# A change to a kernel

A Trainium2 kernel in raw Bass. Each change is traced through the code before it is run; then its result is given, and at the end why.

## The inputs

The reference program's inputs, by name, type and shape:

~~~text
L0_attn_x: float32 [4, 2048, 256]
L0_attn_in_proj_w: float32 [256, 768]
L0_attn_in_proj_b: float32 [768]
L0_attn_out_proj_w: float32 [256, 256]
L0_attn_out_proj_b: float32 [256]
L0_attn_freqs: float32 [2, 3]
L0_attn_mlp_w1: float32 [2, 7, 64]
L0_attn_mlp_b1: float32 [2, 64]
L0_attn_mlp_w2: float32 [2, 64, 64]
L0_attn_mlp_b2: float32 [2, 64]
L0_attn_mlp_w3: float32 [2, 64, 256]
L0_attn_mlp_b3: float32 [2, 256]
L0_attn_decay: float32 [2, 256]
L0_attn_conv_w: float32 [2, 3, 1, 256]
L0_attn_conv_b: float32 [2, 256]
L0_attn_gate_w: float32 [2, 256, 256]
L0_attn_gate_b: float32 [2, 256]
L0_ffn_fast_b: float32 [16, 16]
L0_ffn_w_fc: float32 [1024, 256]
L0_ffn_w_proj: float32 [256, 1024]
L0_ffn_u: float32 [1024, 16]
L0_ffn_v: float32 [16, 256]
L0_ffn_gate: float32 []
~~~

## The kernel

This version passes the check below. Parts that the changes do not touch are left out, as marked.

~~~python
from contextlib import ExitStack
import concourse.bass as bass
from concourse import mybir
F32 = mybir.dt.float32
F32R = mybir.dt.float32r
I32 = mybir.dt.int32
ALU = mybir.AluOpType
ACT = mybir.ActivationFunctionType
AX = mybir.AxisListType
P = 128
B, L, D = 4, 2048, 256
KT = D // P
HID, RANK = 1024, 16
HT = HID // P
ORDERS, FO, EMB = 2, 64, 3
CH = 512
TT = CH // P
CPB = L // CH
NCH = B * CPB
NA = L // P
COLS = B * NA
PADDED = P - 1 + L
NEAR = 3
MID_FROM = (NEAR - 1) * P + 1
FAR_FROM = NEAR * P + 1
FARS = (NA - NEAR - 1) // NEAR
GC = 8
TC = 2
TILES = GC // TC
GROUPS = ORDERS * D // GC
GPI = D // GC // (NCH // ORDERS)
ITERS = NCH // ORDERS
# ... lines 33 to 38 stand in the diff
    with ExitStack() as ctx:
        def sb(name, shape, dt=F32):
            return ctx.enter_context(nc.sbuf_tensor(name, shape, dt))
        def sem(name):
            return ctx.enter_context(nc.semaphore(name))
        Vf = V[:, :, :, :].rearrange("p c n a -> p (c n a)")
# ... lines 45 to 70 stand in the diff
        zpad = sb("zpad", [P, 4, P - 1])
        ones = sb("ones", [P, P])
        win_f = sb("win_f", [P, KT, 3 * D])
        gw_f = sb("gw_f", [P, ORDERS * KT, D])
        us = sb("us", [P, HT, RANK])
        vs = sb("vs", [RANK, D])
        fbT = sb("fbT", [RANK, RANK])
        gcol = sb("gcol", [P, 1])
        uT = sb("uT", [RANK, HID])
        m1 = sb("m1", [RANK, D])
        fsc = sb("fsc", [P, HT])
        fth = sb("fth", [P, 2 * HT])
        psc = sb("psc", [P, KT])
        pth = sb("pth", [P, 2 * KT])
        diag = sb("diag", [P, KT, P])
        weff_hi = sb("weff_hi", [P, KT, HID], F32R)
        weff_lo = sb("weff_lo", [P, KT, HID], F32R)
        projT = sb("projT", [P, HT, D], F32R)
# ... lines 89 to 105 stand in the diff
        stored = sem("stored")
        ctx.enter_context(nc.allow_non_contiguous_dma(reason="a few small vectors, one value a partition"))
        block = ctx.enter_context(nc.Block())
        @block.sync
# ... lines 110 to 136 stand in the diff
            for w in range(4):
                sp.wait_ge(h_ready, w + 1)
                at = 0 if w < KT else P - 1
                load(filters[w * P:(w + 1) * P, at:at + L], hT[:, w, :], stored)
            sp.wait_ge(weff_hi_ready, 1)
            load(fc_hi, weff_hi[:, :, :].bitcast(F32), stored)
            sp.wait_ge(weff_lo_ready, 1)
            load(fc_lo, weff_lo[:, :, :].bitcast(F32), stored)
# ... lines 145 to 161 stand in the diff
            def link(ins):
# ... lines 163 to 190 stand in the diff
                link(dve.tensor_scalar(th[:, m:2 * m], sc[:, :], -0.5, None, ALU.mult))
                for i in range(m):
                    last = dve.tensor_scalar(tern[:, i, :], nat[:, i, :], th[:, m + i:m + i + 1], None, ALU.is_lt)
                link(last)
# ... lines 195 to 315 stand in the diff
    eng.sem_inc(passed, 1)
def split_mm(pe, out, w, x, start, stop, **more):
    pe.matmul(out, w[0], x[0], start=start, stop=False, **more)
    pe.matmul(out, w[1], x[0], start=False, stop=False, **more)
    return pe.matmul(out, w[0], x[1], start=False, stop=stop, **more)
def project_stage(nc, x, xnT_hbm, gc2_hbm, in_b, conv_w, conv_b, gate_b, ident, bv_row, V, GC1, Win, Wgate, eps, half):
    with ExitStack() as ctx:
        def sb(name, shape, dt=F32):
            return ctx.enter_context(nc.sbuf_tensor(name, shape, dt))
        def sem(name):
            return ctx.enter_context(nc.semaphore(name))
        xt = [sb(f"xt{i}", [P, TT, D]) for i in range(2)]
        norms = sb("norms", [P, TT, 11])
        stats, mv, ve, rs, nt = norms[:, :, 0:6], norms[:, :, 6:8], norms[:, :, 8], norms[:, :, 9], norms[:, :, 10]
        xn = [sb("xn_hi", [P, KT, CH], F32R), sb("xn_lo", [P, KT, CH], F32R)]
        ctrl = [sb(f"ctrl{i}", [P, 4, CH + 2]) for i in range(2)]
        xc = sb("xc", [P, 4, CH])
        xcs = [[sb(f"xc_{part}{o}", [P, KT, CH], F32R) for part in ("hi", "lo")] for o in range(ORDERS)]
        table = sb("table", [P, 1])
# ... lines 335 to 337 left out
        pn = ctx.enter_context(nc.psum_tensor("pn", [P, TT, D], F32))
# ... lines 339 to 341 left out
        x_loaded = [sem(f"x_loaded{i}") for i in range(2)]
# ... lines 343 to 361 left out
        ctx.enter_context(nc.allow_non_contiguous_dma(reason="a few small vectors, one value a partition"))
        block = ctx.enter_context(nc.Block())
        def steps(eng, step):
            step(-1, -1)
            step(0, 0)
            with eng.Fori(0, (NCH - 4) // 4) as m:
                batch_of[eng.engine] = m
                for j in range(4):
                    step(m * 4 + (j + 1), 1 + j)
            for s in range(NCH - 3, NCH + 1):
                step(s, s)
        batch_of = {}
        def batch(eng, s, s0):
            return s // CPB if isinstance(s, int) else batch_of[eng.engine] + s0 // CPB
        def tapped(buffer, c, k):
            at = 2 - k if c < KT else k
            return buffer[:, c, at:at + CH]
        def has(s0):
# ... lines 380 to 385 stand in the diff
                for k in range(3):
                    sp.dma_start(kw[:, cs, k], conv_w[o, k, 0, :].rearrange("(c p) -> p c", p=P)).then_inc(bias_in, 16)
# ... lines 388 to 398 stand in the diff
                    wait_alone(sp, xT_mm, s + 2, sp_passed)
                    load_x(s + 3, s0 + 3)
                if ahead:
                    for part, done in ((0, xn_hi_done), (1, xn_split)):
                        wait_alone(sp, done, s + 2, sp_passed)
                        sp.dma_start(xnT_hbm[part, bass.ds(s + 1, 1)].rearrange("c p k t -> (c p) k t"),
                                     xn[part][:, :, :].bitcast(F32)).then_inc(xn_saved[part], 16)
                if back:
                    wait_alone(sp, gc_done, 4 * s + 4, sp_passed)
                    sp.dma_start(gc2_hbm[bass.ds(s - 1, 1)].rearrange("c p k t -> (c p) k t"), xc[:, KT:2 * KT, :]).then_inc(gc2_saved, 16)
            steps(sp, step)
            for part in range(2):
                sp.wait_ge(xn_saved[part], 16 * NCH)
            sp.wait_ge(gc2_saved, 16 * NCH + 16)
        @block.gpsimd
        def _(pool):
            def rstd(c, first=False):
                r = 6 * c
                pool.wait_ge(aggr_done, 4 * c + 4)
                if not first:
                    pool.wait_ge(xn_ready, c)
                pool.tensor_tensor(ve, mv[:, :, 1], eps[:, :], ALU.add).then_inc(rstd_step, 1)
                pool.wait_ge(rstd_step, r + 1)
                pool.tensor_tensor(rs, ve, half[:, :], ALU.pow).then_inc(rstd_step, 1)
                pool.wait_ge(rstd_step, r + 2)
                pool.tensor_tensor(nt, rs, rs, ALU.mult).then_inc(rstd_step, 1)
                pool.wait_ge(rstd_step, r + 3)
                pool.tensor_tensor(nt, nt, ve, ALU.mult).then_inc(rstd_step, 1)
                wait_alone(pool, rstd_step, r + 4, pool_passed)
                pool.tensor_scalar(nt, nt, -0.5, 1.5, ALU.mult, ALU.add).then_inc(rstd_step, 1)
                pool.wait_ge(rstd_step, r + 5)
                pool.tensor_tensor(rs, rs, nt, ALU.mult).then_inc(rstd_step, 1)
            def step(s, s0):
# ... lines 432 to 434 left out
                if back:
                    for c in (1, 3):
                        pool.wait_ge(xc_hi_done, 4 * s - 4 + c + 1)
                        pool.tensor_tensor(xcs[c // KT][1][:, c % KT, :], xc[:, c, :], xcs[c // KT][0][:, c % KT, :].bitcast(F32),
                                           ALU.subtract).then_inc(xc_split_pool, 1)
# ... lines 440 to 442 left out
        def _(dve):
# ... lines 444 to 446 left out
            def statistics(c, c0):
                dve.wait_ge(x_loaded[c0 % 2], (c - c0 % 2) * 8 + 16)
                for i in range(TT):
                    dve.bn_stats(stats[:, i, :], xt[c0 % 2][:, i, :]).then_inc(stat_done, 1)
                for i in range(TT):
                    wait_alone(dve, stat_done, 4 * c + i + 1, dve_passed)
                    dve.bn_aggr(mv[:, i, :], stats[:, i, :]).then_inc(aggr_done, 1)
            def normalise(c, c0):
                dve.wait_ge(rstd_step, 6 * c + 6)
                buf = xt[c0 % 2]
                for i in range(TT):
                    last = dve.tensor_scalar(buf[:, i, :], buf[:, i, :], mv[:, i, 0:1], rs[:, i:i + 1], ALU.subtract, ALU.mult)
                last.then_inc(xn_ready, 1)
            def step(s, s0):
                front, ahead, back = has(s0)
                par, k = s0 % 2, s0 % 4
                def halo(o):
                    cs = slice(KT * o, KT * o + KT)
# ... lines 465 to 476 left out
                def tap(o, k_, before, done):
                    for c in range(KT * o, KT * o + KT):
                        dve.wait_ge(before, 4 * s - 4 + c + 1)
                        dve.scalar_tensor_tensor(out=xc[:, c, :], in0=tapped(ctrl[1 - par], c, k_), scalar=kw[:, c, k_:k_ + 1],
                                                 in1=xc[:, c, :], op0=ALU.mult, op1=ALU.add).then_inc(done, 1)
                def low(c):
                    dve.wait_ge(xc_hi_done, 4 * s - 4 + c + 1)
                    dve.tensor_tensor(xcs[c // KT][1][:, c % KT, :], xc[:, c, :], xcs[c // KT][0][:, c % KT, :].bitcast(F32),
                                      ALU.subtract).then_inc(xc_split_dve, 1)
                def gated(c):
                    dve.wait_ge(gate_done, 4 * s - 4 + c + 1)
                    dve.tensor_tensor(xc[:, c, :], pc[:, c, :], xc[:, c, :], ALU.mult).then_inc(gc_done, 1)
# ... lines 489 to 502 left out
                if front:
                    dve.wait_ge(v_mm, s + 1)
                    dve.tensor_tensor(V[:, :, bass.ds(batch(dve, s, s0), 1), TT * k:TT * k + TT].rearrange("p c n a -> p c (n a)"),
                                      pn[:, :, :].rearrange("p i c -> p c i"),
                                      bv_row[:, :].unsqueeze(2).broadcast_to([P, D, TT]), ALU.add).then_inc(v_stored, 1)
# ... lines 508 to 510 left out
                if ahead:
# ... lines 512 to 514 left out
                    dve.tensor_tensor(xn[1][:, :, :], pT[:, :, :], xn[0][:, :, :].bitcast(F32), ALU.subtract).then_inc(xn_split, 1)
# ... lines 516 to 524 left out
        def _(act):
            act.activation(table[:, :], eps[:, 0:1], ACT.Sigmoid)
            act.wait_ge(bias_in, 16 * 11)
            def step(s, s0):
                front, ahead, back = has(s0)
                par = s0 % 2
                def controls(o):
                    if s0 >= 1 and o == 0:
                        act.wait_ge(xc_ready, 4 * s)
                    for c in range(KT * o, KT * o + KT):
                        act.wait_ge(ctrl_mm, 4 * s + c + 1)
                        act.activation(ctrl[par][:, c, 1:CH + 1], pc[:, c, ::-1] if c < KT else pc[:, c, :], ACT.Identity, bias=cb[:, c:c + 1]).then_inc(ctrl_copied, 1)
                def first_tap(o):
# ... lines 538 to 542 left out
                    for c in range(KT * o, KT * o + KT):
                        act.activation(xc[:, c, :], tapped(ctrl[1 - par], c, 0), ACT.Identity, bias=kb[:, c:c + 1],
                                       scale=kw[:, c, 0:1]).then_inc(tap0_done, 1)
                def high(o):
                    act.wait_ge(gate_mm, 4 * s - 4 + KT * o + KT)
                    for c in range(KT * o, KT * o + KT):
                        act.wait_ge(xc_ready, 4 * s + c + 1)
                        act.activation(xcs[o][0][:, c % KT, :], xc[:, c, :], ACT.Copy).then_inc(xc_hi_done, 1)
                def sigmoid(c):
                    act.wait_ge(gate_mm, 4 * s + c + 1)
                    act.activation(pc[:, c, :], pc[:, c, :], ACT.Sigmoid, bias=gb[:, c:c + 1]).then_inc(gate_done, 1)
# ... lines 554 to 565 left out
                if ahead:
# ... lines 567 to 569 left out
                    act.activation(xn[0][:, :, :], pT[:, :, :], ACT.Copy).then_inc(xn_hi_done, 1)
                if back:
# ... lines 572 to 575 left out
                    act.activation(GC1[:, :, bass.ds(batch(act, s - 1, s0 - 1), 1), TT * pk:TT * pk + TT].rearrange("p c n a -> p c (n a)"),
                                   pn[:, :, :].rearrange("p i c -> p c i"), ACT.Copy).then_inc(gc1_stored, 1)
            steps(act, step)
        @block.tensor
        def _(pe):
            pe.sem_inc(gate_mm, 4)
            pe.sem_inc(gcT_mm, 1)
            def step(s, s0):
                front, ahead, back = has(s0)
                if front:
                    pe.wait_ge(xn_split, s + 1)
                    for c in range(4):
                        if s0 >= 1:
                            pe.wait_ge(gc_done, 4 * s - 4 + c + 1)
                        for k in range(KT):
                            ws = slice(D + c * P, D + (c + 1) * P)
                            last = split_mm(pe, pc[:, c, :], (Win[0][:, k, ws], Win[1][:, k, ws]),
# ... lines 593 to 596 left out
                    for i in range(TT):
                        ts = slice(i * P, (i + 1) * P)
                        for k in range(KT):
                            last = split_mm(pe, pn[:, i, :], (xn[0][:, k, ts], xn[1][:, k, ts]),
                                            (Win[0][:, k, 0:D], Win[1][:, k, 0:D]), k == 0, k == KT - 1)
                    last.then_inc(v_mm, 1)
                def gates(o):
                    pe.wait_ge(xc_split_dve, 2 * s - 2 + o + 1)
                    pe.wait_ge(xc_split_pool, 2 * s - 2 + o + 1)
                    for co in range(KT):
# ... lines 607 to 611 left out
                        for k in range(KT):
                            ws = slice(co * P, (co + 1) * P)
                            last = split_mm(pe, pc[:, c, :], (Wgate[0][:, KT * o + k, ws], Wgate[1][:, KT * o + k, ws]),
# ... lines 615 to 618 left out
                if ahead:
# ... lines 620 to 622 left out
                    for k in range(KT):
                        for i in range(TT):
                            last = pe.transpose(pT[:, k, i * P:(i + 1) * P], xt[(s0 + 1) % 2][:, i, k * P:(k + 1) * P], ident[:, :])
                    last.then_inc(xT_mm, 1)
                if back:
# ... lines 628 to 633 left out
                    for i in range(TT):
                        for k in range(KT):
                            last = pe.transpose(pn[:, TT - 1 - i, k * P:(k + 1) * P], xc[:, k, i * P:(i + 1) * P], ident[:, :])
                    last.then_inc(gcT_mm, 1)
            steps(pe, step)
def mix_stage(nc, x, filters, fc_hi, fc_lo, proj_t, xnT_hbm, xf_hbm, out_b, srow, flag, V, GC1):
    with ExitStack() as ctx:
        def sb(name, shape, dt=F32):
            return ctx.enter_context(nc.sbuf_tensor(name, shape, dt))
        def sem(name):
            return ctx.enter_context(nc.semaphore(name))
        wfc = [sb("wfc_hi", [P, KT, HID], F32R), sb("wfc_lo", [P, KT, HID], F32R)]
        wproj = sb("wproj", [P, HT, D], F32R)
        T = sb("T", [P, TILES, TC, NEAR * P])
        Tmid = sb("Tmid", [P, GC, P])
        xn = [[sb(f"xm_{part}{i}", [P, KT, CH], F32R) for part in ("hi", "lo")] for i in range(2)]
# ... lines 650 to 654 left out
        py = [ctx.enter_context(nc.psum_tensor(f"py{i}", [P, GC, B, NA], F32)) for i in range(2)]
# ... lines 656 to 684 left out
        def _(sp):
# ... lines 686 to 690 left out
            for order in range(ORDERS):
                def body(m, it, i):
                    for g in range(GPI):
                        G = it * GPI + g
                        row = m * (GPI * GC) + (order * D + g * GC)
                        def load(slot, q, A0, s):
                            first = lags(order, A0, NEAR)
                            sp.dma_start(T[:, slot, :, :], hankel[:, bass.ds(row + q * TC, TC), first:first + NEAR * P]).then_inc(s, 16)
# ... lines 699 to 702 left out
                        with sp.If(middle > 0):
                            first = lags(order, NEAR, 1)
                            sp.dma_start(Tmid[:, :, :], hankel[:, bass.ds(row, GC), first:first + P]).then_inc(mid_loaded, 16)
# ... lines 706 to 718 left out
        def _(pool):
            x_tiles = x.rearrange("n (q i p) d -> (n q) p i d", i=TT, p=P)
            def load_xn(c, i):
                for part in range(2):
                    pool.dma_start(xn[i][part][:, :, :].bitcast(F32), xnT_hbm[part, bass.ds(c, 1)].rearrange("c p k t -> (c p) k t")).then_inc(xn_loaded[i], 16)
            def load_xb(it):
                pool.dma_start(xb[:, :, :], x_tiles[bass.ds(it, 1)].rearrange("c p i d -> (c p) i d")).then_inc(xb_loaded, 16)
                wait_alone(pool, xb_loaded, it * 16 + 16, pool_passed)
                pool.tensor_tensor(xb[:, :, :], xb[:, :, :], bo_row[:, :].unsqueeze(1).broadcast_to([P, TT, D]), ALU.add).then_inc(xb_biased, 1)
            def save_xf(it):
                wait_alone(pool, xf_ready, it + 2, pool_passed)
                pool.dma_start(xf_hbm[bass.ds(it, 1)].rearrange("c p i d -> (c p) i d"), xb[:, :, :]).then_inc(xf_saved, 16)
                wait_alone(pool, xf_saved, it * 16 + 16, pool_passed)
            pool.dma_start(bo_row[:, :], bass.AP(out_b.tensor, 0, [[0, P], [1, D]])).then_inc(bo_in, 16)
# ... lines 733 to 736 left out
            with pool.Fori(0, NCH // 2 - 1) as pair:
                for i in range(2):
                    c = pair * 2 + (1 + i)
                    wait_alone(pool, fc_mm, c * HT + HT, pool_passed)
# ... lines 741 to 747 left out
        def _(dve):
            dve.sem_inc(y_out, 2)
            dve.sem_inc(r_split, 2)
            def finish(it):
                dve.wait_ge(proj_mm, it * HT + HT + 2)
                dve.tensor_tensor(pp[:, :, :], pp[:, :, :], srow[:, :].unsqueeze(1).broadcast_to([P, TT, D]), ALU.mult).then_inc(scaled, 1)
                dve.wait_ge(scaled, it + 1)
                dve.wait_ge(xb_biased, it + 1)
                dve.tensor_tensor(xb[:, :, :], pp[:, :, :], xb[:, :, :], ALU.add).then_inc(xf_ready, 1)
            def body(m, it, order):
                for g in range(GPI):
                    for j in range(2):
                        uu = it * HT + (2 * g + j)
                        dve.wait_ge(relu_done, uu + 3)
                        dve.tensor_tensor(r[j][:, :], r[j][:, :], r[j][:, :], ALU.mult).then_inc(sq_done, 1)
                        dve.wait_ge(r_hi_done, uu + 1)
                        dve.tensor_tensor(r_lo[j][:, :], r[j][:, :], r_hi[j][:, :].bitcast(F32), ALU.subtract).then_inc(r_split, 1)
                    G = it * GPI + g
                    c0 = m * (GPI * GC) + g * GC
# ... lines 767 to 769 left out
                    if order == 0:
                        dve.tensor_tensor(out, y, GC1[:, bass.ds(c0, GC)].rearrange("p c n a -> p (c n a)"), ALU.mult).then_inc(y_out, 1)
# ... lines 772 to 777 left out
        def _(act):
            act.sem_inc(relu_done, 2)
            with act.Fori(0, NCH) as it:
                for m in range(HT):
                    uu, j = it * HT + m, m % 2
                    act.wait_ge(fc_mm, uu + HT + 1)
# ... lines 784 to 787 left out
                    act.activation(r_hi[j][:, :], r[j][:, :], ACT.Copy).then_inc(r_hi_done, 1)
        @block.tensor
        def _(pe):
            pe.sem_inc(fc_mm, HT)
# ... lines 792 to 795 left out
            def fc(it, m, i):
                if m == 0:
                    pe.wait_ge(xn_loaded[i], (it - i) * 16 + 32)
                pe.wait_ge(relu_done, it * HT + (m + 1))
# ... lines 800 to 804 left out
            def proj(it, m):
                pe.wait_ge(r_split, it * HT + (m + 3))
                if m == 0:
                    pe.wait_ge(xf_ready, it + 1)
                for i in range(TT):
                    for n, part in enumerate((r_hi, r_lo)):
                        last = pe.matmul(pp[:, i, :], part[m % 2][:, i * P:(i + 1) * P], wproj[:, m, :],
                                         start=(m == 0 and n == 0 and i % 2 == 0), stop=(m == HT - 1 and n == 1),
                                         skip_group_check=True)
# ... lines 814 to 855 left out
def output_stage(nc, out, out_w, gc2_hbm, xf_hbm, ident, V):
    with ExitStack() as ctx:
        def sb(name, shape, dt=F32):
            return ctx.enter_context(nc.sbuf_tensor(name, shape, dt))
        def sem(name):
            return ctx.enter_context(nc.semaphore(name))
# ... lines 862 to 881 left out
        def _(sp):
            sp.dma_start(wo[:, :, :], out_w.rearrange("(k p) c -> p k c", p=P)).then_inc(wo_in, 16)
            def load(m, first):
                for i in range(2):
                    c = m * 2 + i
                    if not first:
                        wait_alone(sp, yg_ready, c + 1, sp_passed)
                    sp.dma_start(gc2[i][:, :, :], gc2_hbm[bass.ds(c, 1)].rearrange("c p k t -> (c p) k t")).then_inc(gc2_loaded[i], 16)
                    if not first:
                        wait_alone(sp, out_saved[i], m * 16, sp_passed)
                    sp.dma_start(xf[i][:, :, :], xf_hbm[bass.ds(c, 1)].rearrange("c p i d -> (c p) i d")).then_inc(xf_loaded[i], 16)
# ... lines 893 to 896 left out
        def _(pool):
            with pool.Fori(0, NCH // 2) as m:
                for i in range(2):
                    c = m * 2 + i
                    wait_alone(pool, out_ready, c + 3, pool_passed)
                    pool.dma_start(out_tiles[bass.ds(c, 1)].rearrange("c p i d -> (c p) i d"), xf[i][:, :, :]).then_inc(out_saved[i], 16)
# ... lines 903 to 905 left out
        def _(act):
            act.sem_inc(yT_mm, 2)
            with act.Fori(0, B) as n:
                for k in range(CPB):
                    c = n * CPB + k
                    act.wait_ge(yT_mm, c + 1)
                    act.activation(ys[k % 2][:, :, :].rearrange("p i c -> p c i"),
                                   V[:, :, bass.ds(n, 1), TT * k:TT * k + TT].rearrange("p c n a -> p c (n a)"),
                                   ACT.Copy).then_inc(ys_ready, 1)
# ... lines 915 to 947 left out
def conv_ffn_kernel(nc, x, in_w, in_b, out_w, out_b, freqs, w1, b1, w2, b2, w3, b3, decay, conv_w, conv_b,
                    gate_w, gate_b, fast_b, w_fc, w_proj, u, v, gate, out):
    filters = nc.dram_tensor("filters", [ORDERS * D, PADDED], F32).ap()
# ... lines 951 to 956 left out
    with ExitStack() as ctx:
        def sb(name, shape, dt=F32):
            return ctx.enter_context(nc.sbuf_tensor(name, shape, dt))
        ident = sb("ident", [P, P])
        bv_row, srow = sb("bv_row", [P, D]), sb("srow", [P, D])
        flag = sb("flag", [1, 1 + GROUPS], I32)
        eps, half = sb("eps", [P, TT]), sb("half", [P, TT])
        V = sb("V", [P, D, B, NA])
        GC1 = sb("GC1", [P, D, B, NA])
        with ExitStack() as weights:
            Win = [weights.enter_context(nc.sbuf_tensor(f"win_{part}", [P, KT, 3 * D], F32R)) for part in ("hi", "lo")]
            Wgate = [weights.enter_context(nc.sbuf_tensor(f"wgate_{part}", [P, ORDERS * KT, D], F32R)) for part in ("hi", "lo")]
# ... lines 969 to 993 left out
~~~

## The check

Each version is built for the chip and then run in the instruction-level simulator with its race detector on. The run must end, and the outputs must be finite and agree with the reference within bounds. A version can fail by a data race, a semaphore race, a deadlock, NaN or inf, wrong values, a read of memory that it has not written, or a refusal by the build. The simulator fills memory that was never written with NaN and refuses most reads of bytes that still belong to an earlier tile.

## Change 1, to the kernel above

~~~diff
--- before.py
+++ after.py
@@ -33,6 +33,7 @@
 ROUND = 12582912.0
 TWO_PI = 6.283185
 LEAST_NORMAL = 1.17549435e-38
+TIME_ROW = 64
 def setup_stage(nc, hbm, ident, bv_row, srow, flag, V, GC1, Win, Wgate, eps, half):
     (in_w, in_b, out_b, freqs, w1, b1, w2, b2, w3, b3, decay, gate_w, fast_b, w_fc, w_proj, u, v, gate,
      filters, fc_hi, fc_lo, proj_t) = hbm
@@ -45,26 +46,24 @@
         Gf = GC1[:, :, :, :].rearrange("p c n a -> p (c n a)")
         hT = Vf[:, 0:4 * L].rearrange("p (w j) -> p w j", w=4)
         fc_nat = Vf[:, 8192:10240].rearrange("p (m d) -> p m d", m=HT)
-        weff = Vf[:, 8192:10240].rearrange("p (k h) -> p k h", k=KT)
         fc_tern = Vf[:, 10240:12288].rearrange("p (m d) -> p m d", m=HT)
         pr_nat = Vf[:, 12288:14336].rearrange("p (k h) -> p k h", k=KT)
         pr_tern = Vf[:, 14336:16384].rearrange("p (k h) -> p k h", k=KT)
-        t = Gf[:, 0:2 * L].rearrange("p (o j) -> p o j", o=ORDERS)
-        enc = Gf[0:2 * EMB, 2 * L:4 * L].rearrange("p (o j) -> p o j", o=ORDERS)
-        h1 = Gf[0:FO, 4 * L:6 * L].rearrange("p (o j) -> p o j", o=ORDERS)
-        h2 = Gf[0:FO, 6 * L:8 * L].rearrange("p (o j) -> p o j", o=ORDERS)
-        jint = Gf[:, 4 * L:6 * L].bitcast(I32).rearrange("p (o j) -> p o j", o=ORDERS)
-        rnd = Gf[0:2 * EMB, 4 * L:5 * L]
-        prow = sb("prow", [2 * EMB, 1], I32)
-        prow_f = sb("prow_f", [2 * EMB, 1])
-        phase = sb("phase", [2 * EMB, 1])
-        f6 = sb("f6", [2 * EMB, ORDERS])
-        w1sc = sb("w1sc", [2 * EMB, ORDERS, FO])
-        w1t = sb("w1t", [1, ORDERS, FO])
-        w2s = sb("w2s", [FO, ORDERS, FO])
-        w3s = sb("w3s", [FO, ORDERS, D])
-        b1s = sb("b1s", [FO, ORDERS])
-        b2s = sb("b2s", [FO, ORDERS])
+        t = Gf[:, 0:L]
+        jint = Gf[:, L:2 * L].bitcast(I32)
+        enc = Gf[0:TIME_ROW + 1, 2 * L:3 * L]
+        rnd = Gf[0:TIME_ROW, 3 * L:4 * L]
+        h1, h2 = Gf[:, 4 * L:5 * L], Gf[:, 5 * L:6 * L]
+        prow = sb("prow", [TIME_ROW, 1], I32)
+        prow_f = sb("prow_f", [TIME_ROW, 1])
+        quarter = sb("quarter", [TIME_ROW, 3])
+        phase = sb("phase", [TIME_ROW, 1])
+        freq = sb("freq", [TIME_ROW, 1])
+        w1s = sb("w1s", [TIME_ROW + 1, ORDERS * FO])
+        w2s = sb("w2s", [ORDERS * FO, ORDERS * FO])
+        w3s = sb("w3s", [ORDERS * FO, ORDERS, D])
+        b1s = sb("b1s", [ORDERS * FO, 1])
+        b2s = sb("b2s", [ORDERS * FO, 1])
         b3s = sb("b3s", [P, ORDERS * KT])
         dec = sb("dec", [P, ORDERS * KT])
         ndec = sb("ndec", [P, ORDERS * KT])
@@ -89,17 +88,17 @@
         peaks = sb("peaks", [P, 2, 4])
         reach = sb("reach", [1, 1 + GROUPS])
         ps = ctx.enter_context(nc.psum_tensor("ps_setup", [P, 8, 512], F32))
-        filter_in, weights_in = sem("filter_in"), sem("weights_in")
-        FILTER_LOADS, WEIGHT_LOADS = 22, 8
-        ident_zero, ident_ready, iota_ready = sem("ident_zero"), sem("ident_ready"), sem("iota_ready")
+        lower, upper = (ps[:, i:i + 4, :].rearrange("p a b -> p (a b)") for i in (0, 4))
+        rank_in, filter_in, proj_in, tern_in = sem("rank_in"), sem("filter_in"), sem("proj_in"), sem("tern_in")
+        RANK_LOADS, FILTER_LOADS, PROJ_LOADS, TERN_LOADS = 4, 15, 3, 2
+        zeros_ready, ident_zero, ident_ready, iota_ready = sem("zeros_ready"), sem("ident_zero"), sem("ident_ready"), sem("iota_ready")
         dve_step = sem("dve_step")
-        angle_ready, enc_ready = sem("angle_ready"), sem("enc_ready")
-        ndec_ready, win_ready, h_ready, pad_ready = sem("ndec_ready"), sem("win_ready"), sem("h_ready"), sem("pad_ready")
+        t_ready, t_row_ready, angle_ready, enc_ready = sem("t_ready"), sem("t_row_ready"), sem("angle_ready"), sem("enc_ready")
+        ndec_ready, win_ready, h_ready = sem("ndec_ready"), sem("win_ready"), sem("h_ready")
         l1_mm, l2_mm, l3_mm = sem("l1_mm"), sem("l2_mm"), sem("l3_mm")
         h1_ready, h2_ready = sem("h1_ready"), sem("h2_ready")
         uT_mm, m1_mm, rank_ready = sem("uT_mm"), sem("m1_mm"), sem("rank_ready")
-        tern_ready, fcT_mm, lr_mm, fcT_read, lr_read = sem("tern_ready"), sem("fcT_mm"), sem("lr_mm"), sem("fcT_read"), sem("lr_read")
-        weff_ready, weff_hi_ready, weff_lo_ready = sem("weff_ready"), sem("weff_hi_ready"), sem("weff_lo_ready")
+        tern_ready, weff_mm, weff_hi_ready, weff_lo_ready = sem("tern_ready"), sem("weff_mm"), sem("weff_hi_ready"), sem("weff_lo_ready")
         projT_mm, proj_ready, srow_mm, diag_ready = sem("projT_mm"), sem("proj_ready"), sem("srow_mm"), sem("diag_ready")
         peak_ready, peakT_mm = sem("peak_ready"), sem("peakT_mm")
         hi_ready = sem("hi_ready")
@@ -110,27 +109,31 @@
         def _(sp):
             def load(dst, src, s):
                 sp.dma_start(dst, src).then_inc(s, 16)
+            load(us[:, :, :], u.rearrange("(m p) r -> p m r", p=P), rank_in)
+            load(vs[:, :], v, rank_in)
+            load(fbT[:, :], fast_b.rearrange("i j -> j i"), rank_in)
+            load(gcol[:, :], bass.AP(gate.tensor, 0, [[0, P], [1, 1]]), rank_in)
+            load(dec[:, :], bass.AP(decay.tensor, 0, [[1, P], [P, ORDERS * KT]]), filter_in)
+            sp.wait_ge(zeros_ready, 4)
             for o in range(ORDERS):
                 for half_ in range(2):
-                    load(f6[half_ * EMB:(half_ + 1) * EMB, o:o + 1], freqs[o:o + 1, :].rearrange("o k -> k o"), filter_in)
-                load(w1sc[:, o, :], w1[o, 0:2 * EMB, :], filter_in)
-                load(w1t[:, o, :], w1[o, 2 * EMB:2 * EMB + 1, :], filter_in)
-                load(w2s[:, o, :], w2[o], filter_in)
-                load(w3s[:, o, :], w3[o], filter_in)
-                load(b1s[:, o:o + 1], b1[o:o + 1, :].rearrange("o f -> f o"), filter_in)
-                load(b2s[:, o:o + 1], b2[o:o + 1, :].rearrange("o f -> f o"), filter_in)
-                load(b3s[:, KT * o:KT * o + KT], b3[o, :].rearrange("(c p) -> p c", p=P), filter_in)
-                load(dec[:, KT * o:KT * o + KT], decay[o, :].rearrange("(c p) -> p c", p=P), filter_in)
-                load(gw_f[:, KT * o:KT * o + KT, :], gate_w[o].rearrange("(k p) c -> p k c", p=P), filter_in)
-            load(us[:, :, :], u.rearrange("(m p) r -> p m r", p=P), weights_in)
-            load(vs[:, :], v, weights_in)
-            load(fbT[:, :], fast_b.rearrange("i j -> j i"), weights_in)
-            load(gcol[:, :], bass.AP(gate.tensor, 0, [[0, P], [1, 1]]), weights_in)
-            load(fc_nat, w_fc.rearrange("(m p) d -> p m d", p=P), weights_in)
-            load(pr_nat, w_proj.rearrange("(k p) h -> p k h", p=P), weights_in)
-            load(win_f[:, :, :], in_w.rearrange("(k p) c -> p k c", p=P), weights_in)
-            load(bv_row[:, :], bass.AP(in_b.tensor, 0, [[0, P], [1, D]]), weights_in)
-            sp.wait_ge(pad_ready, 1)
+                    at = 32 * o + half_ * EMB
+                    load(freq[at:at + EMB, :], freqs[o:o + 1, :].rearrange("o k -> k o"), filter_in)
+                load(w1s[32 * o:32 * o + 2 * EMB, o * FO:(o + 1) * FO], w1[o, 0:2 * EMB, :], filter_in)
+            load(w1s[TIME_ROW:TIME_ROW + 1, :].rearrange("p (o f) -> p o f", o=ORDERS),
+                 bass.AP(w1.tensor, 2 * EMB * FO, [[1, 1], [(2 * EMB + 1) * FO, ORDERS], [1, FO]]), filter_in)
+            load(b1s[:, :], bass.AP(b1.tensor, 0, [[1, ORDERS * FO], [1, 1]]), filter_in)
+            load(b2s[:, :], bass.AP(b2.tensor, 0, [[1, ORDERS * FO], [1, 1]]), filter_in)
+            load(b3s[:, :], bass.AP(b3.tensor, 0, [[1, P], [P, ORDERS * KT]]), filter_in)
+            for o in range(ORDERS):
+                rows = slice(o * FO, (o + 1) * FO)
+                load(w2s[rows, rows], w2[o], filter_in)
+                load(w3s[rows, o, :], w3[o], filter_in)
+            load(fc_nat, w_fc.rearrange("(m p) d -> p m d", p=P), tern_in)
+            load(pr_nat, w_proj.rearrange("(k p) h -> p k h", p=P), tern_in)
+            load(win_f[:, :, :], in_w.rearrange("(k p) c -> p k c", p=P), proj_in)
+            load(gw_f[:, :, :], gate_w.rearrange("o (k p) c -> p (o k) c", p=P), proj_in)
+            load(bv_row[:, :], bass.AP(in_b.tensor, 0, [[0, P], [1, D]]), proj_in)
             rows = filters.rearrange("(w p) j -> p w j", p=P)
             load(rows[:, 0:KT, L:PADDED], zpad[:, 0:KT, :], stored)
             load(rows[:, KT:2 * KT, 0:P - 1], zpad[:, KT:2 * KT, :], stored)
@@ -145,17 +148,17 @@
             sp.wait_ge(proj_ready, 1)
             load(proj_t, projT[:, :, :].bitcast(F32), stored)
             sp.wait_ge(stored, 16 * 9)
+            sp.wait_ge(proj_in, 16 * PROJ_LOADS)
         @block.gpsimd
         def _(pool):
+            pool.iota(jint, [[1, L]], base=0, channel_multiplier=0).then_inc(iota_ready, 1)
+            pool.iota(prow[:, :], [[0, 1]], base=0, channel_multiplier=1).then_inc(iota_ready, 1)
             pool.memset(ident[:, :], 0.0).then_inc(ident_zero, 1)
             pool.wait_ge(ident_zero, 1)
             pool.affine_select(out=ident[:, :], in_=ident[:, :], compare_op=ALU.not_equal, fill=1.0, base=0,
                                pattern=[[-1, P]], channel_multiplier=1).then_inc(ident_ready, 1)
-            pool.iota(jint[:, 0, :], [[-1, L]], base=L - 1, channel_multiplier=0).then_inc(iota_ready, 1)
-            pool.iota(jint[:, 1, :], [[1, L]], base=0, channel_multiplier=0).then_inc(iota_ready, 1)
-            pool.iota(prow[:, :], [[0, 1]], base=0, channel_multiplier=1).then_inc(iota_ready, 1)
-            pool.memset(eps[:, :], 1e-5).then_inc(iota_ready, 1)
-            pool.memset(half[:, :], -0.5).then_inc(iota_ready, 1)
+            pool.memset(eps[:, :], 1e-5)
+            pool.memset(half[:, :], -0.5)
         @block.vector
         def _(dve):
             steps = [0]
@@ -163,28 +166,30 @@
                 steps[0] += 1
                 ins.then_inc(dve_step, 1)
                 dve.wait_ge(dve_step, steps[0])
-            dve.memset(zpad[:, :, :], 0.0).then_inc(pad_ready, 1)
-            dve.wait_ge(iota_ready, 5)
+            for buf in (freq[:, :], w1s[:, :], w2s[:, :], w3s[:, :, :]):
+                dve.memset(buf, 0.0).then_inc(zeros_ready, 1)
+            dve.memset(zpad[:, :, :], 0.0)
+            dve.memset(ones[:, :], 1.0).then_inc(zeros_ready, 1)
+            dve.wait_ge(iota_ready, 2)
             link(dve.tensor_copy(t, jint))
-            link(dve.tensor_scalar(t, t, 1.0 / (L - 1), None, ALU.mult))
+            dve.tensor_scalar(t, t, 1.0 / (L - 1), None, ALU.mult).then_inc(t_ready, 1)
+            dve.wait_ge(t_ready, 1)
             link(dve.tensor_copy(prow_f[:, :], prow[:, :]))
-            link(dve.tensor_scalar(phase[:, :], prow_f[:, :], float(EMB), 0.25, ALU.is_ge, ALU.mult))
+            for i, (first, turn) in enumerate(((EMB, 0.25), (32, -0.25), (32 + EMB, 0.25))):
+                last = dve.tensor_scalar(quarter[:, i:i + 1], prow_f[:, :], float(first), turn, ALU.is_ge, ALU.mult)
+            link(last)
+            link(dve.tensor_reduce(phase[:, :], quarter[:, :], AX.X, ALU.add))
             dve.wait_ge(filter_in, 16 * FILTER_LOADS)
-            for o in range(ORDERS):
-                link(dve.tensor_scalar(enc[:, o, :], t[0:2 * EMB, o, :], f6[:, o:o + 1], phase[:, :], ALU.mult, ALU.add))
-                link(dve.tensor_scalar(rnd, enc[:, o, :], ROUND, None, ALU.add))
-                link(dve.tensor_scalar(rnd, rnd, ROUND, None, ALU.subtract))
-                dve.tensor_tensor(enc[:, o, :], enc[:, o, :], rnd, ALU.subtract).then_inc(angle_ready, 1)
+            turns = enc[0:TIME_ROW, :]
+            link(dve.tensor_scalar(turns, t[0:TIME_ROW, :], freq[:, :], phase[:, :], ALU.mult, ALU.add))
+            link(dve.tensor_scalar(rnd, turns, ROUND, None, ALU.add))
+            link(dve.tensor_scalar(rnd, rnd, ROUND, None, ALU.subtract))
+            dve.tensor_tensor(turns, turns, rnd, ALU.subtract).then_inc(angle_ready, 1)
             link(dve.tensor_scalar(ndec[:, :], dec[:, :], -1.0, None, ALU.mult))
             link(dve.tensor_tensor(ndec[:, :], ndec[:, :], dec[:, :], ALU.min))
-            link(dve.tensor_scalar(ndec[:, :], ndec[:, :], float(L), None, ALU.mult))
-            dve.memset(ones[:, :], 1.0).then_inc(ndec_ready, 1)
-            dve.wait_ge(weights_in, 16 * WEIGHT_LOADS)
-            dve.wait_ge(uT_mm, 1)
-            dve.tensor_copy(uT[:, :], ps[0:RANK, 0:2, :].rearrange("p a b -> p (a b)"))
-            dve.wait_ge(m1_mm, 1)
-            dve.tensor_scalar(m1[:, :], ps[0:RANK, 2, 0:D], gcol[0:RANK, :], None, ALU.mult).then_inc(rank_ready, 1)
-            for nat, tern, sc, th, m, width in ((fc_nat, fc_tern, fsc, fth, HT, D), (pr_nat, pr_tern, psc, pth, KT, HID)):
+            dve.tensor_scalar(ndec[:, :], ndec[:, :], float(L), None, ALU.mult).then_inc(ndec_ready, 1)
+            dve.wait_ge(tern_in, 16 * TERN_LOADS)
+            def ternary(nat, tern, sc, th, m, width):
                 link(dve.tensor_reduce(sc[:, :], nat, AX.X, ALU.add, apply_absolute_value=True))
                 link(dve.tensor_scalar(sc[:, :], sc[:, :], 1.0 / width, 1e-5, ALU.mult, ALU.max))
                 dve.tensor_scalar(th[:, 0:m], sc[:, :], 0.5, None, ALU.mult)
@@ -195,121 +200,125 @@
                 for i in range(m):
                     last = dve.scalar_tensor_tensor(out=tern[:, i, :], in0=nat[:, i, :], scalar=th[:, i:i + 1],
                                                     in1=tern[:, i, :], op0=ALU.is_gt, op1=ALU.subtract)
-                link(last)
+                return last
+            link(ternary(fc_nat, fc_tern, fsc, fth, HT, D))
             for i in range(HT):
                 last = dve.tensor_scalar(fc_tern[:, i, :], fc_tern[:, i, :], fsc[:, i:i + 1], None, ALU.mult)
             last.then_inc(tern_ready, 1)
+            def filter_tile(w):
+                dve.wait_ge(win_ready, w + 1)
+                dve.wait_ge(l3_mm, w + 1)
+                features = (lower, upper)[w % 2]
+                dve.scalar_tensor_tensor(out=hT[:, w, :], in0=features[:, ::-1] if w < KT else features,
+                                         scalar=b3s[:, w:w + 1], in1=hT[:, w, :], op0=ALU.add, op1=ALU.mult).then_inc(h_ready, 1)
+                dve.wait_ge(h_ready, w + 1)
+                for i, (first, end) in enumerate(((MID_FROM, FAR_FROM), (FAR_FROM, L))):
+                    part = hT[:, w, L - end:L - first] if w < KT else hT[:, w, first:end]
+                    dve.tensor_reduce(peaks[:, i, w:w + 1], part, AX.X, ALU.max, apply_absolute_value=True).then_inc(peak_ready, 1)
+            filter_tile(0)
+            ternary(pr_nat, pr_tern, psc, pth, KT, HID).then_inc(tern_ready, 1)
+            filter_tile(1)
+            dve.wait_ge(hi_ready, 2)
+            dve.tensor_tensor(Win[1][:, :, :], win_f[:, :, :], Win[0][:, :, :].bitcast(F32), ALU.subtract)
+            dve.tensor_tensor(Wgate[1][:, :, :], gw_f[:, :, :], Wgate[0][:, :, :].bitcast(F32), ALU.subtract)
+            filter_tile(2)
             dve.wait_ge(ident_ready, 1)
             for k in range(KT):
                 last = dve.tensor_scalar(diag[:, k, :], ident[:, :], psc[:, k:k + 1], None, ALU.mult)
             last.then_inc(diag_ready, 1)
-            dve.wait_ge(hi_ready, 2)
-            dve.tensor_tensor(Win[1][:, :, :], win_f[:, :, :], Win[0][:, :, :].bitcast(F32), ALU.subtract)
-            dve.tensor_tensor(Wgate[1][:, :, :], gw_f[:, :, :], Wgate[0][:, :, :].bitcast(F32), ALU.subtract)
-            for w in range(4):
-                dve.wait_ge(win_ready, w + 1)
-                dve.wait_ge(l3_mm, w + 1)
-                b4 = 4 * (w % 2)
-                dve.scalar_tensor_tensor(out=hT[:, w, :], in0=ps[:, b4:b4 + 4, :].rearrange("p a b -> p (a b)"),
-                                         scalar=b3s[:, w:w + 1], in1=hT[:, w, :], op0=ALU.add, op1=ALU.mult).then_inc(h_ready, 1)
-            dve.wait_ge(h_ready, 4)
-            for i, first in enumerate((MID_FROM, FAR_FROM)):
-                dve.tensor_reduce(peaks[:, i, 0:KT], hT[:, 0:KT, 0:L - first], AX.X, ALU.max, apply_absolute_value=True)
-                last = dve.tensor_reduce(peaks[:, i, KT:2 * KT], hT[:, KT:2 * KT, first:L], AX.X, ALU.max, apply_absolute_value=True)
-            last.then_inc(peak_ready, 1)
-            dve.wait_ge(fcT_mm, 1)
-            link(dve.tensor_copy(Vf[:, 8192:10240], ps[:, 0:4, :].rearrange("p a b -> p (a b)")))
-            dve.wait_ge(lr_mm, 1)
-            dve.tensor_tensor(Vf[:, 8192:10240], Vf[:, 8192:10240],
-                              ps[:, 4:8, :].rearrange("p a b -> p (a b)"), ALU.add).then_inc(weff_ready, 1)
+            filter_tile(3)
+            dve.wait_ge(peak_ready, 8)
+            dve.tensor_tensor(peaks[:, 0, :], peaks[:, 0, :], peaks[:, 1, :], ALU.max).then_inc(peak_ready, 1)
             dve.wait_ge(weff_hi_ready, 1)
-            dve.tensor_tensor(weff_lo[:, :, :], weff, weff_hi[:, :, :].bitcast(F32), ALU.subtract).then_inc(weff_lo_ready, 1)
-            dve.wait_ge(projT_mm, 1)
-            dve.tensor_copy(projT[:, :, :].rearrange("p m d -> p (m d)"), ps[:, 0:4, :].rearrange("p a b -> p (a b)")).then_inc(proj_ready, 1)
+            dve.tensor_tensor(weff_lo[:, :, :].rearrange("p k h -> p (k h)"), lower,
+                              weff_hi[:, :, :].bitcast(F32).rearrange("p k h -> p (k h)"), ALU.subtract).then_inc(weff_lo_ready, 1)
             dve.wait_ge(srow_mm, 1)
-            dve.tensor_copy(srow[:, :], ps[:, 4, 0:D])
+            dve.tensor_copy(srow[:, :], ps[:, 0, 0:D])
             dve.wait_ge(peakT_mm, 1)
-            link(dve.tensor_reduce(reach[:, 0:1], ps[0:1, 6, :], AX.X, ALU.max))
-            link(dve.tensor_reduce(reach[:, 1:1 + GROUPS], ps[0:1, 5, :].rearrange("p (g c) -> p g c", c=GC), AX.X, ALU.max))
+            link(dve.tensor_reduce(reach[:, 0:1], ps[0:1, 2, :], AX.X, ALU.max))
+            link(dve.tensor_reduce(reach[:, 1:1 + GROUPS], ps[0:1, 1, :].rearrange("p (g c) -> p g c", c=GC), AX.X, ALU.max))
             link(dve.tensor_scalar(reach[:, :], reach[:, :], LEAST_NORMAL, None, ALU.is_ge))
             link(dve.tensor_copy(flag[:, :], reach[:, :]))
         @block.scalar
         def _(act):
-            for o in range(ORDERS):
-                act.wait_ge(angle_ready, o + 1)
-                act.activation(enc[:, o, :], enc[:, o, :], ACT.Sin, scale=TWO_PI).then_inc(enc_ready, 1)
-            act.wait_ge(filter_in, 16 * FILTER_LOADS)
-            for o in range(ORDERS):
-                act.wait_ge(l1_mm, o + 1)
-                act.activation(h1[:, o, :], ps[0:FO, 4 * o:4 * o + 4, :].rearrange("p a b -> p (a b)"), ACT.Gelu,
-                               bias=b1s[:, o:o + 1]).then_inc(h1_ready, 1)
-            for o in range(ORDERS):
-                act.wait_ge(l2_mm, o + 1)
-                act.activation(h2[:, o, :], ps[0:FO, 4 * o:4 * o + 4, :].rearrange("p a b -> p (a b)"), ACT.Gelu,
-                               bias=b2s[:, o:o + 1]).then_inc(h2_ready, 1)
+            act.wait_ge(uT_mm, 1)
+            act.activation(uT[:, :], ps[0:RANK, 4:6, :].rearrange("p a b -> p (a b)"), ACT.Copy).then_inc(rank_ready, 1)
+            act.wait_ge(m1_mm, 1)
+            act.activation(m1[:, :], ps[0:RANK, 6, 0:D], ACT.Identity, scale=gcol[0:RANK, :]).then_inc(rank_ready, 1)
+            act.wait_ge(t_ready, 1)
+            act.activation(enc[TIME_ROW:TIME_ROW + 1, :], t[TIME_ROW:TIME_ROW + 1, :], ACT.Copy).then_inc(t_row_ready, 1)
+            act.wait_ge(angle_ready, 1)
+            act.activation(enc[0:TIME_ROW, :], enc[0:TIME_ROW, :], ACT.Sin, scale=TWO_PI).then_inc(enc_ready, 1)
+            def window(w):
+                act.activation(hT[:, w, :], t[:, ::-1] if w < KT else t, ACT.Exp, scale=ndec[:, w:w + 1]).then_inc(win_ready, 1)
             act.wait_ge(ndec_ready, 1)
-            for w in range(4):
-                act.activation(hT[:, w, :], t[:, w // KT, :], ACT.Exp, scale=ndec[:, w:w + 1]).then_inc(win_ready, 1)
-            act.wait_ge(weights_in, 16 * WEIGHT_LOADS)
+            window(0)
+            window(1)
+            act.wait_ge(l1_mm, 1)
+            act.activation(h1, lower, ACT.Gelu, bias=b1s[:, :]).then_inc(h1_ready, 1)
+            act.wait_ge(proj_in, 16 * PROJ_LOADS)
             act.activation(Win[0][:, :, :], win_f[:, :, :], ACT.Copy).then_inc(hi_ready, 1)
+            act.wait_ge(l2_mm, 1)
+            act.activation(h2, upper, ACT.Gelu, bias=b2s[:, :]).then_inc(h2_ready, 1)
             act.activation(Wgate[0][:, :, :], gw_f[:, :, :], ACT.Copy).then_inc(hi_ready, 1)
-            act.wait_ge(weff_ready, 1)
-            act.activation(weff_hi[:, :, :], weff, ACT.Copy).then_inc(weff_hi_ready, 1)
+            window(2)
+            window(3)
+            act.wait_ge(weff_mm, 1)
+            act.activation(weff_hi[:, :, :].rearrange("p k h -> p (k h)"), lower, ACT.Copy).then_inc(weff_hi_ready, 1)
+            act.wait_ge(projT_mm, 1)
+            act.activation(projT[:, :, :].rearrange("p m d -> p (m d)"), upper, ACT.Copy).then_inc(proj_ready, 1)
         @block.tensor
         def _(pe):
-            pe.wait_ge(weights_in, 16 * WEIGHT_LOADS)
+            pe.wait_ge(rank_in, 16 * RANK_LOADS)
             pe.wait_ge(ident_ready, 1)
             for m in range(HT):
-                last = pe.transpose(ps[0:RANK, m // 4, (m % 4) * P:(m % 4 + 1) * P], us[:, m, :], ident[:, :])
+                last = pe.transpose(ps[0:RANK, 4 + m // 4, (m % 4) * P:(m % 4 + 1) * P], us[:, m, :], ident[:, :])
             last.then_inc(uT_mm, 1)
-            pe.matmul(ps[0:RANK, 2, 0:D], fbT[:, :], vs[:, :], start=True, stop=True).then_inc(m1_mm, 1)
-            pe.wait_ge(rank_ready, 1)
+            pe.matmul(ps[0:RANK, 6, 0:D], fbT[:, :], vs[:, :], start=True, stop=True).then_inc(m1_mm, 1)
             pe.wait_ge(filter_in, 16 * FILTER_LOADS)
-            for o in range(ORDERS):
-                pe.wait_ge(enc_ready, o + 1)
-                for j in range(4):
-                    js = slice(j * 512, j * 512 + 512)
-                    pe.matmul(ps[0:FO, 4 * o + j, :], w1sc[:, o, :], enc[:, o, js], start=True, stop=False)
-                    last = pe.matmul(ps[0:FO, 4 * o + j, :], w1t[:, o, :], t[0:1, o, js], start=False, stop=True)
-                last.then_inc(l1_mm, 1)
-            for o in range(ORDERS):
-                pe.wait_ge(h1_ready, o + 1)
-                for j in range(4):
-                    last = pe.matmul(ps[0:FO, 4 * o + j, :], w2s[:, o, :], h1[:, o, j * 512:j * 512 + 512], start=True, stop=True)
-                last.then_inc(l2_mm, 1)
-            pe.wait_ge(h2_ready, 2)
+            pe.wait_ge(t_row_ready, 1)
+            pe.wait_ge(enc_ready, 1)
+            for j in range(4):
+                last = pe.matmul(ps[:, j, :], w1s[:, :], enc[:, j * 512:j * 512 + 512], start=True, stop=True)
+            last.then_inc(l1_mm, 1)
+            pe.wait_ge(h1_ready, 1)
+            pe.wait_ge(rank_ready, 2)
+            for j in range(4):
+                last = pe.matmul(ps[:, 4 + j, :], w2s[:, :], h1[:, j * 512:j * 512 + 512], start=True, stop=True)
+            last.then_inc(l2_mm, 1)
+            pe.wait_ge(h2_ready, 1)
             for w in range(4):
                 if w >= 2:
                     pe.wait_ge(h_ready, w - 1)
                 o, c = w // KT, w % KT
                 for j in range(4):
-                    last = pe.matmul(ps[:, 4 * (w % 2) + j, :], w3s[:, o, c * P:(c + 1) * P], h2[:, o, j * 512:j * 512 + 512],
+                    last = pe.matmul(ps[:, 4 * (w % 2) + j, :], w3s[:, o, c * P:(c + 1) * P], h2[:, j * 512:j * 512 + 512],
                                      start=True, stop=True)
                 last.then_inc(l3_mm, 1)
             pe.wait_ge(tern_ready, 1)
             pe.wait_ge(h_ready, 3)
             for k in range(KT):
-                for m in range(HT):
-                    last = pe.transpose(ps[:, 2 * k + m // 4, (m % 4) * P:(m % 4 + 1) * P], fc_tern[:, m, k * P:(k + 1) * P], ident[:, :])
-            last.then_inc(fcT_mm, 1)
+                ks = slice(k * P, (k + 1) * P)
+                for j in range(2):
+                    pe.matmul(ps[:, 2 * k + j, :], m1[:, ks], uT[:, j * 512:j * 512 + 512], start=True, stop=False, skip_group_check=True)
+                    for i in range(4):
+                        last = pe.matmul(ps[:, 2 * k + j, i * P:(i + 1) * P], fc_tern[:, 4 * j + i, ks], ident[:, :],
+                                         start=False, stop=(i == 3), skip_group_check=True)
+            last.then_inc(weff_mm, 1)
+            pe.wait_ge(tern_ready, 2)
             pe.wait_ge(h_ready, 4)
-            for k in range(KT):
-                for j in range(2):
-                    last = pe.matmul(ps[:, 4 + 2 * k + j, :], m1[:, k * P:(k + 1) * P], uT[:, j * 512:j * 512 + 512],
-                                     start=True, stop=True)
-            last.then_inc(lr_mm, 1)
-            pe.wait_ge(weff_ready, 1)
             for m in range(HT):
                 for k in range(KT):
-                    last = pe.transpose(ps[:, m // 2, (m % 2) * D + k * P:(m % 2) * D + (k + 1) * P],
+                    last = pe.transpose(ps[:, 4 + m // 2, (m % 2) * D + k * P:(m % 2) * D + (k + 1) * P],
                                         pr_tern[:, k, m * P:(m + 1) * P], ident[:, :])
             last.then_inc(projT_mm, 1)
             pe.wait_ge(diag_ready, 1)
-            pe.matmul(ps[:, 4, 0:D], ones[:, :], diag[:, :, :].rearrange("p k c -> p (k c)"), start=True, stop=True).then_inc(srow_mm, 1)
-            pe.wait_ge(peak_ready, 1)
+            pe.wait_ge(weff_lo_ready, 1)
+            pe.matmul(ps[:, 0, 0:D], ones[:, :], diag[:, :, :].rearrange("p k c -> p (k c)"), start=True, stop=True).then_inc(srow_mm, 1)
+            pe.wait_ge(peak_ready, 9)
             for i in range(2):
                 for w in range(4):
-                    last = pe.transpose(ps[0:1, 5 + i, w * P:(w + 1) * P], peaks[:, i, w:w + 1], ident[:, :])
+                    last = pe.transpose(ps[0:1, 1 + i, w * P:(w + 1) * P], peaks[:, i, w:w + 1], ident[:, :])
             last.then_inc(peakT_mm, 1)
 def wait_alone(eng, sem, value, passed):
     eng.wait_ge(sem, value)
@@ -380,6 +389,11 @@
             return 0 <= s0 < NCH, s0 + 1 < NCH, s0 >= 1
         @block.sync
         def _(sp):
+            x_tiles = x.rearrange("n (q i p) d -> (n q) p i d", i=TT, p=P)
+            def load_x(c, c0):
+                sp.dma_start(xt[c0 % 2][:, :, :], x_tiles[bass.ds(c, 1)].rearrange("c p i d -> (c p) i d")).then_inc(x_loaded[c0 % 2], 16)
+            load_x(0, 0)
+            load_x(1, 1)
             sp.dma_start(cb, in_b[D:3 * D].rearrange("(c p) -> p c", p=P)).then_inc(bias_in, 16)
             for o in range(ORDERS):
                 cs = slice(KT * o, KT * o + KT)
@@ -388,11 +402,6 @@
                 sp.dma_start(kb[:, cs], conv_b[o, :].rearrange("(c p) -> p c", p=P)).then_inc(bias_in, 16)
                 sp.dma_start(gb[:, cs], gate_b[o, :].rearrange("(c p) -> p c", p=P)).then_inc(bias_in, 16)
             sp.sem_inc(gc2_saved, 16)
-            x_tiles = x.rearrange("n (q i p) d -> (n q) p i d", i=TT, p=P)
-            def load_x(c, c0):
-                sp.dma_start(xt[c0 % 2][:, :, :], x_tiles[bass.ds(c, 1)].rearrange("c p i d -> (c p) i d")).then_inc(x_loaded[c0 % 2], 16)
-            load_x(0, 0)
-            load_x(1, 1)
             def step(s, s0):
                 front, ahead, back = has(s0)
                 if s0 + 3 < NCH:
~~~

### Trace

**Step 1, the hunks in order.**
- Constant: `TIME_ROW = 64`.
- Buffers: `t`, `jint`, `enc`, `rnd`, `h1`, `h2` are re-cut in `Gf`. Both orders are stacked on partitions. `freq`, `quarter`, `w1s` and stacked `w2s`/`w3s`/`b1s`/`b2s` replace the per-order tensors. `weff` goes.
- Semaphores: `rank_in`, `filter_in`, `proj_in`, `tern_in`, `zeros_ready`, `t_ready`, `t_row_ready`, `weff_mm` come in. `pad_ready`, `weights_in`, `weff_ready`, `fcT_mm`, `lr_mm` go.
- sync: loads are reordered, and `sp.wait_ge(pad_ready, 1)` is removed in favour of `sp.wait_ge(zeros_ready, 4)`.
- gpsimd: iota first; the `eps`/`half` memsets lose their increments.
- vector: zeroing memsets, angle work on 64 rows, `filter_tile`, two calls of `ternary`.
- scalar and tensor: PSUM halves `lower` (banks 0-3) and `upper` (banks 4-7); low-rank and ternary products are summed in PSUM.
- project_stage: `load_x(0)`, `load_x(1)` move earlier.

**Step 2, load counts.** rank: `us`, `vs`, `fbT`, `gcol` = 4. filter: `dec` 1, two `freq` and one `w1s` per order = 6, the time row 1, `b1s`/`b2s`/`b3s` 3, `w2s` and `w3s` per order 4; total 15. proj: `win_f`, `gw_f`, `bv_row` = 3. tern: 2. `stored`: two pads, four filters, two fc, one proj = 9. All equal the constants.

**Step 3, first DVE instructions against the sync queue.** DVE issues:
`for buf in (freq[:, :], w1s[:, :], w2s[:, :], w3s[:, :, :]): dve.memset(buf, 0.0).then_inc(zeros_ready, 1)`, giving 1, 2, 3, 4; then
`dve.memset(zpad[:, :, :], 0.0)` with no increment; then
`dve.memset(ones[:, :], 1.0).then_inc(zeros_ready, 1)`, giving 5.
The sync side waits `sp.wait_ge(zeros_ready, 4)`. Does 4 cover everything sync touches afterwards? For `freq`, `w1s`, `w2s`, `w3s` it does: the value 4 arrives when the `w3s` memset completes.

**Step 4, the zpad read.** After that wait, sync issues the filter, tern and proj loads with no other wait, then
`load(rows[:, 0:KT, L:PADDED], zpad[:, 0:KT, :], stored)` and `load(rows[:, KT:2 * KT, 0:P - 1], zpad[:, KT:2 * KT, :], stored)`.
The removed line stood directly before these. The next wait on the queue is `sp.wait_ge(h_ready, w + 1)`, behind both. The zpad memset comes after the fourth increment in DVE order, and only the fifth increment stands behind it. The value 4 therefore says nothing about zpad. The loads issued between do not help: none depends on zpad's memset, and issue on sync is not completion on DVE. The Trainium skill's overview states that engines run in parallel and are ordered only through semaphores. The write by DVE and the DMA read of zpad are unordered: a data race over 4 × 127 fp32 per partition. In time the memset (508 elements at about 1 ns) probably ends before sync has issued its many loads, so the values may well be zeros, but no edge makes that so.

**Step 5, `ones`.** PE reads it in the `srow` matmul after `diag_ready`, a much later DVE increment. The DVE instructions between carry waits for completion through `link`, so the memset is behind it. Closed.

**Step 6, angles.** `quarter` gives +0.25 for p≥3, -0.25 for p≥32, +0.25 for p≥35. The sums are 0 (0-2), 0.25 (3-31), 0 (32-34), 0.25 (35-63). Rows 6-31 and 38-63 have zero `freq` and zero `w1s` rows, so they contribute finite × 0. Row 64 of `enc` is written by ACT from `t[64]` after `t_ready`, and PE waits `t_row_ready` and `enc_ready`. The matmul takes K = 65 in both operands. Every read row is written.

**Step 7, block-diagonal layers.** `w2s` is zeroed, then its two 64×64 blocks are loaded. `w3s[rows, o]` leaves the other order's rows zero, so `h2` with 128 rows gives order o only. Reversal for w < KT moves from `t` to `t[:, ::-1]` and `features[:, ::-1]`; these agree. The peak slices `L - end:L - first` mirror lags first..end-1; the later max of `peaks[:, 0]` with `peaks[:, 1]` restores "from MID".

**Step 8, PSUM banks.** `uT` uses 4-5 and `m1` uses 6; ACT reads 4-5 while PE writes 6, which are different banks. l1 writes 0-3. l2 writes 4-7 behind `rank_ready` 2. l3 w=0 writes 0-3 behind `h1_ready`; w=1 writes 4-7 behind `h2_ready`; w=2 and w=3 wait `h_ready` 1 and 2. The weff product writes 0-3 behind `h_ready` 3; projT writes 4-7 behind `h_ready` 4. `srow` in bank 0 waits `weff_lo_ready`, which follows `weff_hi_ready`, so both readers of `lower` are done. Banks 1-2 come after that. No bank is shared at once.

**Step 9, the weff accumulation.** In each bank the `m1` matmul with `start=True` covers all 512 columns; four identity matmuls with `start=False` add at disjoint 128-column slices. The skill's PSUM page says a matmul without the first flag adds where the bit is set; the first matmul set them all. The sum is `fc_tern` transposed plus the low-rank part. Values hold.

**Step 10, deadlock walk.** DVE `filter_tile(0)` waits for l3_mm 1, which needs `h2_ready`; ACT reaches it after windows 0 and 1, h1, and `proj_in`, all independent of DVE's wait. `filter_tile(1)` precedes `hi_ready` 2, which ACT gives after h2. `filter_tile(2)` needs window 2, which follows. `weff_hi_ready` needs `tern_ready` 1 and `h_ready` 3. `peak_ready` reaches 8, then 9. Nothing is circular.

**Step 11, remaining waits.** DVE's reads of `win_f`/`gw_f` follow `hi_ready`, behind ACT's `proj_in` wait. The `gcol` scale on ACT is behind PE's `rank_in`. `eps` and `half` are read in the next stage only, on the far side of the block's end. In project_stage the x loads only move ahead of small loads on the same queue, and `statistics` waits `x_loaded`. No fault.

**Step 12, weighing.** The single finding is zpad: the pad wait is gone and its replacement stops one increment short, while the zpad memset itself signals nothing. The missing order holds on every schedule, so the race detector should report the DMA read of zpad against the DVE memset before any output is compared. A read of `zpad` before it is written is a lesser possibility. The forecast is a data race.

Verdict before the run: it fails with a data race (chance of passing: 5 in 100).

### Result

The version failed with a data race.

~~~text
RaceCondition: Single-core race (core 0)
READ(zpad) without proper synchronization with prior op WRITE(zpad) which is DVE instruction #5, but this READ is only synchronized with DVE instructions through #4. The current op is SDMA packets on HWDGE queue of SP (qSPDynamicHW) engines 0,1,2,3,4,5,6,7,8,9,10,11,12,13,14,15 (#24 on engine 0).
Prior Instruction I-112 : DVE Memset out=[dt.float32@zpad_set:[[508, 128], [1, 508]]] mode=Const constant=0 
Current Instruction I-77 :  SP DMACopy out=[dt.float32@filters_set+2048:[[2175, 128], [278400, 2], [1, 127]]] in=[dt.float32@zpad_set:[[508, 128], [127, 2], [1, 127]]] queue=qSPDynamicHW mode=Copy oob_is_err=True cce_op=AluOpType.bypass single_packet=False ant_dge_precooked=True  update:S[stored]+=16
~~~

## Trying a fix

Step 4 found it: I-112 is the `zpad` memset, DVE #5; I-77, the SP pad load, is ordered only through #4, the `w3s` memset behind `zeros_ready` 4. The memset must signal, and SP must wait for 5 where `pad_ready` was awaited; the loads between need only 4.

~~~diff
--- before.py
+++ after.py
@@ -136,4 +136,5 @@
             load(bv_row[:, :], bass.AP(in_b.tensor, 0, [[0, P], [1, D]]), proj_in)
             rows = filters.rearrange("(w p) j -> p w j", p=P)
+            sp.wait_ge(zeros_ready, 5)
             load(rows[:, 0:KT, L:PADDED], zpad[:, 0:KT, :], stored)
             load(rows[:, KT:2 * KT, 0:P - 1], zpad[:, KT:2 * KT, :], stored)
@@ -169,5 +170,5 @@
             for buf in (freq[:, :], w1s[:, :], w2s[:, :], w3s[:, :, :]):
                 dve.memset(buf, 0.0).then_inc(zeros_ready, 1)
-            dve.memset(zpad[:, :, :], 0.0)
+            dve.memset(zpad[:, :, :], 0.0).then_inc(zeros_ready, 1)
             dve.memset(ones[:, :], 1.0).then_inc(zeros_ready, 1)
             dve.wait_ge(iota_ready, 2)
~~~

The fifth increment now belongs to the `zpad` memset, so the wait for 5 orders both pad loads behind it. The `ones` memset makes 6, which no wait counts; it is ordered after the five counted by DVE. DVE waits for nothing before these memsets, so no deadlock arises. The remaining risk is a later fault that this race hid, such as wrong filter values or the unsignalled `eps` and `half` memsets. Chance of passing: 87 in 100.

The patched version passed the check.

The run confirms the cause: with both hunks in place the check passes and no second fault shows; the patched version was not run on a chip. The patch cures the fault: the new wait holds the pad loads and what follows them on the sync queue, so the loads before them keep their wait for 4 and no part of the change is given up. Raising that earlier wait to 5 would also serve, but would hold those loads too (not run). Neither hunk was run alone, so the run does not show that the memset must signal: with the wait alone, the value 5 would come from the `ones` memset, which stands behind the `zpad` memset on DVE.

## Why change 1 failed

The rule that decides, from the message and the code, is that a wait for a count does not cover a write that the engine issues after the increment that brings that count. Before the change the zpad memset raised a semaphore of its own, `pad_ready`, and the sync queue waited for it ahead of the pad loads.

On a chip the order is also missing: the Trainium skill's overview says that engines synchronize only through semaphores. The 19 loads issued between probably let the memset finish first, so actual harm is possible but not shown (not run).

The trace in hindsight. Steps 3 and 4 decided it. Recounted: 4 × 127 = 508 elements, and the load counts 4, 15, 3, 2 and 9 agree with the code. One detail of step 1 is false: it lists `filter_in` among the semaphores that come in, but the kernel before the change already had it, and there its load count changes from 22 to 15. Step 11's "on the far side of the block's end" for `eps` and `half` rests on what the block's end does, which is not printed. The patched version leaves those two memsets without increments and passes, so the check raises no objection to them. The `ones` memset of step 5 keeps its increment, now the sixth, which no wait counts; PE's read of `ones` is still ordered through `diag_ready`. The trace named no second fault.

To carry over. When a change swaps one semaphore for a counted one, list the producer's instructions in order with the count after each, and check that the wait's value takes in an increment raised by, or ordered after, the last write of each buffer that the waiting queue then reads or writes. A write without an increment leaves the count as it was, so a wait for that count does not cover it.
